# A change to a kernel

A Trainium2 kernel in raw Bass. Each change is traced through the code before it is run; then its result is given, and at the end why.

## The inputs

From the reference program:

~~~python
kernel_name = 'mk_conv_seq_d1_conv_nchw256_r2_398f8d'
_drawn_inputs = setup_inputs
def setup_inputs(seed: int=0):
    np.random.seed(seed)
    _w = jnp.asarray
    def _rec_inputs():
        import jax
        import jax.numpy as jnp
        _gk = jax.random.key(seed)
        x = -0.0002928 + 1 * jax.random.normal(jax.random.fold_in(_gk, 1), (4, 128, 32, 32), jnp.float32)
        return x
    x = _rec_inputs()
    def _L0_conv_setup():
        import jax, jax.numpy as jnp
        import numpy as np
        EPS = 1e-05
        N_GROUPS = 4
        key = jax.random.key(seed)
        ks = jax.random.split(key, 4)
        B, C, H, W = (4, 128, 32, 32)
        x = jax.random.normal(ks[0], (B, C, H, W), dtype=jnp.float32)
        gn_gamma = jnp.ones((C,), dtype=jnp.float32)
        gn_beta = jnp.zeros((C,), dtype=jnp.float32)
        w_qkv = jax.random.normal(ks[1], (3 * C, C), dtype=jnp.float32) / np.sqrt(C)
        b_qkv = jnp.zeros((3 * C,), dtype=jnp.float32)
        w_out = jax.random.normal(ks[2], (C, C), dtype=jnp.float32) / np.sqrt(C)
        b_out = jnp.zeros((C,), dtype=jnp.float32)
        return {'x': x, 'gn_gamma': gn_gamma, 'gn_beta': gn_beta, 'w_qkv': w_qkv, 'b_qkv': b_qkv, 'w_out': w_out, 'b_out': b_out}
    _L0_conv_all = _L0_conv_setup()
    _L0_conv_in = {k: v for k, v in _L0_conv_all.items() if k in ('gn_gamma', 'gn_beta', 'w_qkv', 'b_qkv', 'w_out', 'b_out')}
    del _L0_conv_all
    return {'x': x, 'L0_conv_gn_gamma': _L0_conv_in['gn_gamma'], 'L0_conv_gn_beta': _L0_conv_in['gn_beta'], 'L0_conv_w_qkv': _L0_conv_in['w_qkv'], 'L0_conv_b_qkv': _L0_conv_in['b_qkv'], 'L0_conv_w_out': _L0_conv_in['w_out'], 'L0_conv_b_out': _L0_conv_in['b_out']}
def setup_inputs(seed=0):
    import zlib
    import numpy as np
    out = dict(_drawn_inputs(seed))
    spreads = {'L0_conv_gn_gamma': (1.0, 0.2),
     'L0_conv_gn_beta': (0.0, 0.1),
     'L0_conv_b_qkv': (0.0, 0.1),
     'L0_conv_b_out': (0.0, 0.1)}
    factors = {}
    for name, (base, spread) in spreads.items():
        noise = np.random.default_rng([zlib.crc32(name.encode()), seed]).standard_normal(out[name].shape)
        drawn = base * np.exp(spread * noise) if base else spread * noise
        out[name] = jnp.asarray(drawn.astype(out[name].dtype))
    for name, factor in factors.items():
        out[name] = (out[name] * factor).astype(out[name].dtype)
    return out
~~~

## The kernel

This version passes the check below.

~~~python
import concourse.bass as bass
from concourse import mybir
from contextlib import ExitStack
def attention_kernel(nc, x, vectors, weights, out):
    fp32 = mybir.dt.float32
    fp32r = mybir.dt.float32r
    ALU = mybir.AluOpType
    ACT = mybir.ActivationFunctionType
    AX = mybir.AxisListType
    BATCHES, C, H, W = x.shape
    N = H * W
    GROUPS = 4
    CG = C // GROUPS
    EPS = 1e-5
    SCALE = float(C) ** -0.5
    HALF = 512
    HALVES = N // HALF
    BLOCKS = N // 128
    QB = HALF // 128
    KB = HALF // 128
    PAIR = BLOCKS // QB
    PJ = 6
    K0, Q0, K1, Q1, VA, VB = range(PJ)
    RING = 4
    x_v = x.rearrange("b c h w -> b c (h w)")
    out_v = out.rearrange("b c h w -> b c (h w)")
    ctx = ExitStack()
    with ctx:
        def sb(name, shape, dt=fp32):
            return ctx.enter_context(nc.sbuf_tensor(name, shape, dt))
        def ps(name, shape):
            return ctx.enter_context(nc.psum_tensor(name, shape, fp32))
        def sem(name):
            return ctx.enter_context(nc.semaphore(name))
        xs = sb("xs", [C, BATCHES * N])
        vecs = sb("vecs", [C, 6])
        GAMMA, BETA, BQ, BK, BV, BOUT = (vecs[:, i:i + 1] for i in range(6))
        ws = sb("ws", [128, 4, C])
        WQ_T, WK_T, WV, WOUT_T = (ws[:, i, :] for i in range(4))
        blank = sb("blank", [128, 128])
        ident = sb("ident", [128, 128])
        group_mean = sb("group_mean", [128, 128])
        minus_mean = sb("minus_mean", [128, 128])
        minus_half = sb("minus_half", [128, BATCHES])
        centring = sb("centring", [128, 128])
        wq_hi, wq_lo = sb("wq_hi", [C, C], fp32r), sb("wq_lo", [C, C], fp32r)
        wk_hi, wk_lo = sb("wk_hi", [C, C], fp32r), sb("wk_lo", [C, C], fp32r)
        wv_out = sb("wv_out", [C, C])
        bq_scaled = sb("bq_scaled", [C, 1])
        out_bias = sb("out_bias", [C, 1])
        stats = sb("stats", [C, BATCHES * HALVES, 6])
        mean_var = sb("mean_var", [C, BATCHES, 2])
        spread = sb("spread", [C, BATCHES])
        var_eps = sb("var_eps", [C, BATCHES])
        rstd = sb("rstd", [C, BATCHES])
        norm_a = sb("norm_a", [C, BATCHES])
        norm_b = sb("norm_b", [C, BATCHES])
        y = sb("y", [C, N])
        y_hi, y_lo = sb("y_hi", [C, N], fp32r), sb("y_lo", [C, N], fp32r)
        y_keys = sb("y_keys", [C, N])
        q_hi, q_lo = sb("q_hi", [C, N], fp32r), sb("q_lo", [C, N], fp32r)
        k_hi, k_lo = sb("k_hi", [C, 2 * N], fp32r), sb("k_lo", [C, 2 * N], fp32r)
        v_hi, v_lo = sb("v_hi", [128, N], fp32r), sb("v_lo", [128, N], fp32r)
        neg_max = sb("neg_max", [128, BLOCKS])
        row_sum = sb("row_sum", [128, BLOCKS])
        inv_sum = sb("inv_sum", [128, BLOCKS])
        probs = sb("probs", [128, RING, N])
        pt_hi = sb("pt_hi", [128, 2, BLOCKS, HALF], fp32r)
        pt_lo = sb("pt_lo", [128, 2, BLOCKS, HALF], fp32r)
        result = sb("result", [C, 2, HALF])
        scores = ps("scores", [128, 2, N])
        turned = ps("turned", [128, 2, HALF])
        mixed = ps("mixed", [C, HALF])
        projected = ps("projected", [128, HALF])
        FIRST_BANK = (projected, mixed, turned[:, 0, :], turned[:, 1, :])
        SECOND_SUMS = scores[:, 1, HALF:N]
        DEV, MINUS_MEAN, VARIANCE = 0, 8, 16
        s_x = [sem(f"x_loaded{b}") for b in range(BATCHES)]
        s_x_half = sem("second_half_of_first_x_loaded")
        s_w = sem("weights_loaded")
        s_vecs = sem("vectors_loaded")
        s_blank = sem("blank_made")
        s_const = sem("constants_made")
        s_step = sem("dve_step")
        s_means = sem("channel_means_ready")
        s_gmean = sem("group_means_ready")
        s_spread = sem("channel_spreads_ready")
        s_gvar = sem("group_variances_ready")
        s_var_eps = sem("variance_eps_ready")
        s_rstd = sem("rstd_ready")
        s_norm = sem("norm_ready")
        s_w_hi = sem("weight_heads_ready")
        s_w_lo = sem("weight_tails_ready")
        s_wv = sem("folded_weights_ready")
        s_wv_out = sem("folded_weights_taken")
        s_y = sem("y_ready")
        s_y_0a = sem("first_y_left_half_ready")
        s_y_0b = sem("first_y_right_half_ready")
        s_y_hi_0 = sem("first_y_head_half_ready")
        s_y_lo_0a = sem("first_y_tail_left_half_ready")
        s_y_lo_0b = sem("first_y_tail_right_half_ready")
        s_y_hi = sem("y_head_ready")
        s_y_lo = sem("y_tail_ready")
        s_y_keys = sem("y_keys_ready")
        s_pj = sem("projected_ready")
        s_pj_hi = sem("projection_head_ready")
        s_pj_lo = sem("projection_tail_ready")
        s_scores = sem("scores_ready")
        s_max = sem("max_ready")
        s_exp = sem("exp_ready")
        s_inv = sem("inv_sum_ready")
        s_probs = sem("probs_normalised")
        s_turned = sem("probs_turned")
        s_pt_hi = sem("turned_head_ready")
        s_pt_lo = sem("turned_tail_ready")
        s_mixed = sem("mixed_chunk_done")
        s_result = sem("result_ready")
        s_stored = [sem("stored_even"), sem("stored_odd")]
        s_pool = sem("pool_go")
        block_ctx = ctx.enter_context(nc.Block())
        def wait(eng, s, value):
            if isinstance(value, int) and value <= 0:
                return
            eng.wait_ge(s, value)
        @block_ctx.sync
        def _(sp):
            sp.dma_start(xs[:, 0:HALF], x_v[0, :, 0:HALF]).then_inc(s_x[0], 16)
            sp.dma_start(ws[:, :, :], weights.rearrange("p (t c) -> p t c", t=4)).then_inc(s_w, 16)
            for b in range(1, BATCHES):
                sp.dma_start(xs[:, b * N:(b + 1) * N], x_v[b]).then_inc(s_x[b], 16)
            def store(b, g):
                sp.wait_ge(s_result, PAIR_GROUPS * b + g + 1)
                sp.dma_start(out_v[b, :, g * HALF:(g + 1) * HALF] if isinstance(b, int) else
                             out_v[bass.ds(b, 1), :, g * HALF:(g + 1) * HALF].rearrange("b c n -> (b c) n"),
                             result[:, g, :]).then_inc(s_stored[g], 16)
            with sp.Fori(0, BATCHES) as b:
                for g in range(PAIR_GROUPS):
                    store(b, g)
            for g in range(PAIR_GROUPS):
                sp.wait_ge(s_stored[g], 16 * BATCHES)
        @block_ctx.gpsimd
        def _(pool):
            pool.memset(ident[:, :], 0.0).then_inc(s_const, 1)
            pool.memset(group_mean[:, :], 0.0).then_inc(s_const, 1)
            pool.memset(minus_half[:, :], -0.5).then_inc(s_const, 1)
            pool.wait_ge(s_const, 3)
            pool.affine_select(out=ident[:, :], in_=ident[:, :], compare_op=ALU.not_equal, fill=1.0,
                               base=0, pattern=[[-1, 128]], channel_multiplier=1).then_inc(s_const, 1)
            for g in range(GROUPS):
                pool.wait_ge(s_const, 4 + g)
                pool.memset(group_mean[g * CG:(g + 1) * CG, g * CG:(g + 1) * CG], 1.0 / CG).then_inc(s_const, 1)
            pool.wait_ge(s_const, 4 + GROUPS)
            pool.tensor_tensor(centring[:, :], ident[:, :], group_mean[:, :], ALU.subtract).then_inc(s_const, 1)
            pool.tensor_scalar(minus_mean[:, :], group_mean[:, :], -1.0, None, ALU.mult).then_inc(s_const, 1)
            def rstd_of(lo, hi, n):
                pool.wait_ge(s_var_eps, n)
                pool.tensor_tensor(rstd[:, lo:hi], var_eps[:, lo:hi], minus_half[:, lo:hi],
                                   ALU.pow).then_inc(s_rstd, 1)
            def normalised_second():
                pool.wait_ge(s_norm, 2)
                pool.wait_ge(s_y_lo_0a, 1)
                pool.wait_ge(s_y_lo_0b, 1)
                pool.wait_ge(s_y_keys, 1)
                pool.tensor_scalar(y[:, :], xs[:, N:2 * N], norm_a[:, 1:2], norm_b[:, 1:2],
                                   ALU.mult, ALU.add).then_inc(s_y, 1)
            def y_tail(c):
                pool.wait_ge(s_y, c)
                pool.wait_ge(s_y_hi, c)
                pool.tensor_tensor(y_lo[:, :], y[:, :], y_hi[:, :].bitcast(fp32),
                                   ALU.subtract).then_inc(s_y_lo, 1)
            def normalise(b, i):
                pool.wait_ge(s_inv, BLOCKS * b + i + 1)
                pool.sem_inc(s_pool, 1)
                pool.tensor_scalar(probs[:, i % RING, :], probs[:, i % RING, :], inv_sum[:, i:i + 1], 1.0,
                                   ALU.mult, ALU.mult).then_inc(s_probs, 1)
            rstd_of(0, 1, 1)
            right = slice(HALF, N)
            pool.wait_ge(s_norm, 1)
            pool.tensor_scalar(y[:, right], xs[:, right], norm_a[:, 0:1], norm_b[:, 0:1],
                               ALU.mult, ALU.add).then_inc(s_y_0b, 1)
            pool.wait_ge(s_y_0b, 1)
            pool.wait_ge(s_y_hi_0, 2)
            pool.tensor_tensor(y_lo[:, right], y[:, right], y_hi[:, right].bitcast(fp32),
                               ALU.subtract).then_inc(s_y_lo_0b, 1)
            rstd_of(1, 2, 2)
            normalised_second()
            normalise(0, 0)
            normalise(0, 1)
            y_tail(1)
            def steps(b, lo, hi, last=False, first=False):
                for i in range(lo, hi):
                    if i == 3 and not first:
                        y_tail(b + 1)
                    if i + 2 < BLOCKS:
                        normalise(b, i + 2)
                    elif not last:
                        normalise(b + 1, i + 2 - BLOCKS)
                    if first and i == 2:
                        rstd_of(2, BATCHES, 3)
            steps(0, 0, QB, first=True)
            with pool.Fori(0, BATCHES - 1) as b:
                steps(b, QB, BLOCKS)
                steps(b + 1, 0, QB)
            steps(BATCHES - 1, QB, BLOCKS, last=True)
        @block_ctx.scalar
        def _(act):
            act.dma_start(xs[:, HALF:N], x_v[0, :, HALF:N]).then_inc(s_x_half, 16)
            act.dma_start(vecs[:, :], vectors).then_inc(s_vecs, 16)
            def y_head(c):
                act.wait_ge(s_y, c)
                act.wait_ge(s_pj, PJ * c - PJ + Q1 + 1)
                act.activation(y_hi[:, :], y[:, :], ACT.Copy).then_inc(s_y_hi, 1)
            def keep_y(c):
                if isinstance(c, int):
                    act.wait_ge(s_y_0a, 1)
                    act.wait_ge(s_y_0b, 1)
                else:
                    act.wait_ge(s_y, c)
                if not isinstance(c, int) or c >= 1:
                    act.wait_ge(s_pj, PJ * c)
                act.activation(y_keys[:, :], y[:, :], ACT.Copy).then_inc(s_y_keys, 1)
            def projection_head(c, p, bank=projected):
                act.wait_ge(s_pj, PJ * c + p + 1)
                bank = bank[:, 0:HALF]
                if p in (K0, K1):
                    half = bass.ds(c % 2 * N + (p - K0) // 2 * HALF, HALF)
                    act.activation(k_hi[:, half], bank, ACT.Identity, bias=BK).then_inc(s_pj_hi, 1)
                elif p in (Q0, Q1):
                    half = bass.ds((p - Q0) // 2 * HALF, HALF)
                    act.activation(q_hi[:, half], bank, ACT.Identity,
                                   bias=bq_scaled[:, :]).then_inc(s_pj_hi, 1)
                else:
                    half = bass.ds((p - VA) * HALF, HALF)
                    act.activation(v_hi[:, half], bank, ACT.Copy).then_inc(s_pj_hi, 1)
            def exponentials(b, i):
                act.wait_ge(s_max, BLOCKS * b + i + 1)
                wait(act, s_turned, 2 * (BLOCKS * b + i - RING + 1))
                act.activation(probs[:, i % RING, :], scores[:, i % 2, :], ACT.Exp,
                               bias=neg_max[:, i:i + 1], accum_out=row_sum[:, i:i + 1]).then_inc(s_exp, 1)
            def turned_heads(b, i):
                g = i // QB
                if i % QB == 0:
                    wait(act, s_mixed, QB * (PAIR_GROUPS * b + g - 1))
                for j in range(2):
                    act.wait_ge(s_turned, 2 * (BLOCKS * b + i) + j + 1)
                    act.activation(pt_hi[:, g, j * KB:(j + 1) * KB, i % QB * 128:(i % QB + 1) * 128],
                                   turned[:, j, :].rearrange("p (k n) -> p k n", k=KB),
                                   ACT.Copy).then_inc(s_pt_hi, 1)
            act.wait_ge(s_w, 16)
            act.activation(wq_hi[:, :], WQ_T, ACT.Copy, scale=SCALE).then_inc(s_w_hi, 1)
            act.activation(wk_hi[:, :], WK_T, ACT.Copy).then_inc(s_w_hi, 1)
            act.wait_ge(s_norm, 1)
            for h in range(HALVES):
                half = slice(h * HALF, (h + 1) * HALF)
                act.activation(y_hi[:, half], xs[:, half], ACT.Identity, scale=norm_a[:, 0:1],
                               bias=norm_b[:, 0:1]).then_inc(s_y_hi_0, 1)
            act.wait_ge(s_w_lo, 3)
            for p in (K0, Q0, K1, Q1):
                projection_head(0, p, FIRST_BANK[p])
            keep_y(0)
            exponentials(0, 0)
            y_head(1)
            exponentials(0, 1)
            def steps(b, lo, hi, last=False, first=False):
                for i in range(lo, hi):
                    if i == 4:
                        projection_head(b, VB)
                    if i in (5, 6) and not last:
                        projection_head(b + 1, {5: Q0, 6: K1}[i])
                    turned_heads(b, i)
                    if i == 2:
                        projection_head(b, VA)
                    if i in (4, 7) and not last:
                        projection_head(b + 1, {4: K0, 7: Q1}[i])
                    if i + 2 < BLOCKS:
                        exponentials(b, i + 2)
                    elif not last:
                        exponentials(b + 1, i + 2 - BLOCKS)
                    if i == 2 and not first:
                        y_head(b + 1)
                    if i == 4 and not last:
                        keep_y(b + 1)
            steps(0, 0, QB, first=True)
            with act.Fori(0, BATCHES - 1) as b:
                steps(b, QB, BLOCKS)
                steps(b + 1, 0, QB)
            steps(BATCHES - 1, QB, BLOCKS, last=True)
        @block_ctx.vector
        def _(dve):
            steps_done = [0]
            def step(ins):
                steps_done[0] += 1
                ins.then_inc(s_step, 1)
            def own_steps():
                dve.wait_ge(s_step, steps_done[0])
            def half_stats(b, h):
                if b > 0:
                    dve.wait_ge(s_x[b], 16)
                else:
                    dve.wait_ge((s_x[0], s_x_half)[h], 16)
                step(dve.bn_stats(stats[:, b * HALVES + h, :],
                                  xs[:, b * N + h * HALF:b * N + (h + 1) * HALF]))
            def channel_stats(lo, hi):
                own_steps()
                for b in range(lo, hi):
                    mm = dve.bn_aggr(mean_var[:, b, :], stats[:, b * HALVES:(b + 1) * HALVES, :]
                                     .rearrange("p a k -> p (a k)"))
                    mm.then_inc(s_means, 1)
            def channel_spreads(lo, hi, matmuls, sums):
                dve.wait_ge(s_gmean, matmuls)
                for b in range(lo, hi):
                    deviation = sums[:, DEV + b:DEV + b + 1]
                    mm = dve.scalar_tensor_tensor(out=spread[:, b:b + 1], in0=deviation, scalar=deviation,
                                                  in1=mean_var[:, b, 1:2], op0=ALU.mult, op1=ALU.add)
                    mm.then_inc(s_spread, 1)
            def variances(lo, hi, n, sums):
                dve.wait_ge(s_gvar, n)
                dve.tensor_scalar(var_eps[:, lo:hi], sums[:, VARIANCE + lo:VARIANCE + hi], EPS, None,
                                  ALU.add).then_inc(s_var_eps, 1)
            def coefficients(lo, hi, n, minus_means):
                dve.wait_ge(s_rstd, n)
                step(dve.tensor_scalar(norm_a[:, lo:hi], rstd[:, lo:hi], GAMMA, None, ALU.mult))
                own_steps()
                for b in range(lo, hi):
                    mm = dve.scalar_tensor_tensor(out=norm_b[:, b:b + 1], in0=minus_means[:, MINUS_MEAN + b:MINUS_MEAN + b + 1], scalar=norm_a[:, b:b + 1],
                                                  in1=BETA, op0=ALU.mult, op1=ALU.add)
                    if b == hi - 1:
                        mm.then_inc(s_norm, 1)
                    else:
                        step(mm)
            def normalised(c, source):
                dve.wait_ge(s_y_lo, c - 1)
                dve.wait_ge(s_y_keys, c)
                dve.tensor_scalar(y[:, :], xs[:, bass.ds(source * N, N)], norm_a[:, bass.ds(source, 1)],
                                  norm_b[:, bass.ds(source, 1)], ALU.mult, ALU.add).then_inc(s_y, 1)
            def projection_tail(c, p, bank=projected):
                dve.wait_ge(s_pj_hi, PJ * c + p + 1)
                bank = bank[:, 0:HALF]
                if p in (K0, K1):
                    half = bass.ds(c % 2 * N + (p - K0) // 2 * HALF, HALF)
                    dve.scalar_tensor_tensor(out=k_lo[:, half], in0=bank, scalar=BK,
                                             in1=k_hi[:, half].bitcast(fp32), op0=ALU.add,
                                             op1=ALU.subtract).then_inc(s_pj_lo, 1)
                elif p in (Q0, Q1):
                    half = bass.ds((p - Q0) // 2 * HALF, HALF)
                    dve.scalar_tensor_tensor(out=q_lo[:, half], in0=bank, scalar=bq_scaled[:, :],
                                             in1=q_hi[:, half].bitcast(fp32), op0=ALU.add,
                                             op1=ALU.subtract).then_inc(s_pj_lo, 1)
                else:
                    half = bass.ds((p - VA) * HALF, HALF)
                    dve.tensor_tensor(v_lo[:, half], bank, v_hi[:, half].bitcast(fp32),
                                      ALU.subtract).then_inc(s_pj_lo, 1)
            def maximum(b, i):
                dve.wait_ge(s_scores, BLOCKS * b + i + 1)
                dve.tensor_reduce(neg_max[:, i:i + 1], scores[:, i % 2, :], AX.X, ALU.max,
                                  negate=True).then_inc(s_max, 1)
            def inverse_sum(b, i):
                dve.wait_ge(s_exp, BLOCKS * b + i + 1)
                dve.reciprocal(inv_sum[:, i:i + 1], row_sum[:, i:i + 1]).then_inc(s_inv, 1)
            def turned_tails(b, i):
                g = i // QB
                for j in range(2):
                    dve.wait_ge(s_pt_hi, 2 * (BLOCKS * b + i) + j + 1)
                    at = (slice(None), g, slice(j * KB, (j + 1) * KB), slice(i % QB * 128, (i % QB + 1) * 128))
                    dve.tensor_tensor(pt_lo[at], turned[:, j, :].rearrange("p (k n) -> p k n", k=KB),
                                      pt_hi[at].bitcast(fp32), ALU.subtract).then_inc(s_pt_lo, 1)
            def results(b, g, bank=mixed):
                group = PAIR_GROUPS * b + g
                dve.wait_ge(s_mixed, QB * (group + 1))
                if not isinstance(b, int) or b >= 1:
                    dve.wait_ge(s_stored[g], 16 * b)
                dve.scalar_tensor_tensor(out=result[:, g, :], in0=bank[:, :], scalar=out_bias[:, :],
                                         in1=xs[:, bass.ds(b * N + g * HALF, HALF)], op0=ALU.add,
                                         op1=ALU.add).then_inc(s_result, 1)
            dve.memset(blank[:, :], 0.0).then_inc(s_blank, 1)
            half_stats(0, 0)
            half_stats(0, 1)
            channel_stats(0, 1)
            channel_spreads(0, 1, 1, projected)
            dve.wait_ge(s_w_hi, 1)
            dve.scalar_tensor_tensor(out=wq_lo[:, :], in0=WQ_T, scalar=SCALE,
                                     in1=wq_hi[:, :].bitcast(fp32), op0=ALU.mult,
                                     op1=ALU.subtract).then_inc(s_w_lo, 1)
            variances(0, 1, 1, projected)
            dve.wait_ge(s_w_hi, 2)
            dve.tensor_tensor(wk_lo[:, :], WK_T, wk_hi[:, :].bitcast(fp32),
                              ALU.subtract).then_inc(s_w_lo, 1)
            dve.wait_ge(s_vecs, 16)
            coefficients(0, 1, 1, mixed)
            left = slice(0, HALF)
            dve.wait_ge(s_norm, 1)
            dve.tensor_scalar(y[:, left], xs[:, left], norm_a[:, 0:1], norm_b[:, 0:1],
                              ALU.mult, ALU.add).then_inc(s_y_0a, 1)
            dve.tensor_scalar(bq_scaled[:, :], BQ, SCALE, None, ALU.mult).then_inc(s_w_lo, 1)
            dve.wait_ge(s_y_0a, 1)
            dve.wait_ge(s_y_hi_0, 1)
            dve.tensor_tensor(y_lo[:, left], y[:, left], y_hi[:, left].bitcast(fp32),
                              ALU.subtract).then_inc(s_y_lo_0a, 1)
            dve.wait_ge(s_wv, 1)
            dve.tensor_copy(wv_out[:, :], scores[:, 1, 0:C]).then_inc(s_wv_out, 1)
            dve.tensor_tensor(out_bias[:, :], scores[:, 1, C:C + 1], BOUT, ALU.add).then_inc(s_wv_out, 1)
            half_stats(1, 0)
            half_stats(1, 1)
            channel_stats(1, 2)
            channel_spreads(1, 2, 4, SECOND_SUMS)
            projection_tail(0, K0, FIRST_BANK[K0])
            projection_tail(0, Q0, FIRST_BANK[Q0])
            variances(1, 2, 2, SECOND_SUMS)
            projection_tail(0, K1, FIRST_BANK[K1])
            coefficients(1, 2, 2, SECOND_SUMS)
            maximum(0, 0)
            projection_tail(0, Q1, FIRST_BANK[Q1])
            half_stats(2, 0)
            inverse_sum(0, 0)
            maximum(0, 1)
            half_stats(2, 1)
            half_stats(3, 0)
            inverse_sum(0, 1)
            def steps(b, lo, hi, last=False, first=False):
                for i in range(lo, hi):
                    ahead = (b, i + 2) if i + 2 < BLOCKS else (b + 1, i + 2 - BLOCKS)
                    if i == 4:
                        projection_tail(b, VB)
                    if i == 6 and not last:
                        projection_tail(b + 1, K1)
                        turned_tails(b, i)
                    if i + 2 < BLOCKS or not last:
                        maximum(*ahead)
                    if i == 5 and not last:
                        projection_tail(b + 1, Q0)
                    if i != 6 or last:
                        turned_tails(b, i)
                    if i == 2:
                        projection_tail(b, VA)
                    if i == 4 and not last:
                        projection_tail(b + 1, K0)
                    if i + 2 < BLOCKS or not last:
                        inverse_sum(*ahead)
                    if i == 7:
                        results(b, 0)
                    if i == 7 and not last:
                        projection_tail(b + 1, Q1)
                    if first and i == 0:
                        half_stats(3, 1)
                        channel_stats(2, BATCHES)
                    if first and i == 1:
                        channel_spreads(2, BATCHES, 6, mixed)
                    if first and i == 2:
                        variances(2, BATCHES, 3, mixed)
                    if first and i == 3:
                        coefficients(2, BATCHES, 3, mixed)
                    if i == 2 and not first:
                        normalised(b + 1, (b + 1) % BATCHES)
                    if i == 3 and not first:
                        results(b - 1, 1)
            steps(0, 0, QB, first=True)
            with dve.Fori(0, BATCHES - 1) as b:
                steps(b, QB, BLOCKS)
                steps(b + 1, 0, QB)
            steps(BATCHES - 1, QB, BLOCKS, last=True)
            results(BATCHES - 1, 1, projected)
        @block_ctx.tensor
        def _(pe):
            def group_means(lo, hi, sums, minus_means):
                pe.wait_ge(s_means, hi)
                pe.matmul(sums[:, DEV + lo:DEV + hi], centring[:, :], mean_var[:, lo:hi, 0],
                          start=True, stop=True).then_inc(s_gmean, 1)
                pe.matmul(minus_means[:, MINUS_MEAN + lo:MINUS_MEAN + hi], minus_mean[:, :],
                          mean_var[:, lo:hi, 0], start=True, stop=True).then_inc(s_gmean, 1)
            def group_variances(lo, hi, sums):
                pe.wait_ge(s_spread, hi)
                pe.matmul(sums[:, VARIANCE + lo:VARIANCE + hi], group_mean[:, :], spread[:, lo:hi],
                          start=True, stop=True).then_inc(s_gvar, 1)
            def split_product(to, w_hi, w_lo, m_hi, m_lo):
                pe.matmul(to, w_hi, m_hi, start=True, stop=False)
                pe.matmul(to, w_hi, m_lo, start=False, stop=False)
                return pe.matmul(to, w_lo, m_hi, start=False, stop=True)
            def projection(c, p, bank=projected):
                if bank is projected:
                    wait(pe, s_pj_lo, PJ * c + p)
                if p == K0 and not isinstance(c, int):
                    pe.wait_ge(s_y_lo, c)
                if p in (K0, K1, Q0, Q1):
                    h = p // 2
                    w_hi, w_lo = (wk_hi, wk_lo) if p in (K0, K1) else (wq_hi, wq_lo)
                    half = slice(h * HALF, (h + 1) * HALF)
                    mm = split_product(bank[:, 0:HALF], w_hi[:, :], w_lo[:, :], y_hi[:, half], y_lo[:, half])
                else:
                    if p == VA:
                        pe.wait_ge(s_y_keys, c + 1)
                    for j in range(KB):
                        key = ((p - VA) * KB + j) * 128
                        mm = pe.matmul(projected[:, j * 128:(j + 1) * 128], y_keys[:, key:key + 128],
                                       wv_out[:, :], start=True, stop=True)
                mm.then_inc(s_pj, 1)
            def block_scores(b, i):
                if i == 0:
                    pe.wait_ge(s_pj_lo, PJ * b + K1 + 1)
                if i == QB:
                    pe.wait_ge(s_pj_lo, PJ * b + Q1 + 1)
                wait(pe, s_exp, BLOCKS * b + i - 1)
                query = slice(i * 128, (i + 1) * 128)
                keys = [bass.ds(b % 2 * N + h * HALF, HALF) for h in range(HALVES)]
                to = [scores[:, i % 2, h * HALF:(h + 1) * HALF] for h in range(HALVES)]
                for h in range(HALVES):
                    pe.matmul(to[h], q_hi[:, query], k_hi[:, keys[h]], start=True, stop=False)
                    pe.matmul(to[h], q_hi[:, query], k_lo[:, keys[h]], start=False, stop=False)
                for h in range(HALVES):
                    mm = pe.matmul(to[h], q_lo[:, query], k_hi[:, keys[h]], start=False, stop=True)
                mm.then_inc(s_scores, 1)
            def turn(b, i):
                pe.wait_ge(s_probs, BLOCKS * b + i + 1)
                for j in range(2):
                    wait(pe, s_pt_lo, 2 * (BLOCKS * b + i - 1) + j + 1)
                    for k in range(KB):
                        key = (j * KB + k) * 128
                        mm = pe.transpose(turned[:, j, k * 128:(k + 1) * 128],
                                          probs[:, i % RING, key:key + 128], ident[:, :])
                    mm.then_inc(s_turned, 1)
            def mix(b, g, chunk, bank=mixed):
                group = PAIR_GROUPS * b + g
                if chunk == 0 and bank is mixed:
                    wait(pe, s_result, group)
                    if not isinstance(b, int):
                        pe.wait_ge(s_norm, 3)
                if chunk % 2 == 0:
                    pe.wait_ge(s_pt_lo, 2 * (QB * group + QB - 1) + chunk // 2 + 1)
                    if g == 0:
                        pe.wait_ge(s_pj_lo, PJ * b + (VA, VB)[chunk // 2] + 1)
                for k in range(PAIR * chunk, PAIR * (chunk + 1)):
                    channels = slice(k * 128, (k + 1) * 128)
                    pe.matmul(bank[:, :], v_hi[:, channels], pt_hi[:, g, k, :], start=(k == 0), stop=False)
                    pe.matmul(bank[:, :], v_hi[:, channels], pt_lo[:, g, k, :], start=False, stop=False)
                    mm = pe.matmul(bank[:, :], v_lo[:, channels], pt_hi[:, g, k, :], start=False,
                                   stop=(k == BLOCKS - 1))
                mm.then_inc(s_mixed, 1)
            def keep_warm(count):
                for _ in range(count):
                    pe.matmul(scores[:, 0, 0:128], blank[:, :], blank[:, :], start=True, stop=True)
            pe.wait_ge(s_blank, 1)
            keep_warm(WARM[0])
            pe.wait_ge(s_const, 6 + GROUPS)
            group_means(0, 1, projected, mixed)
            keep_warm(WARM[1])
            group_variances(0, 1, projected)
            pe.wait_ge(s_w, 16)
            pe.wait_ge(s_vecs, 16)
            pe.matmul(scores[:, 1, 0:C], WV, WOUT_T, start=True, stop=True)
            pe.matmul(scores[:, 1, C:C + 1], WOUT_T, BV, start=True, stop=True).then_inc(s_wv, 1)
            keep_warm(WARM[2])
            pe.wait_ge(s_norm, 1)
            pe.wait_ge(s_w_lo, 2)
            halves = [slice(h * HALF, (h + 1) * HALF) for h in range(HALVES)]
            to = [bank[:, 0:HALF] for bank in FIRST_BANK]
            def head_products(p, w_hi, w_lo):
                pe.matmul(to[p], w_hi[:, :], y_hi[:, halves[p // 2]], start=True, stop=False)
                pe.matmul(to[p], w_lo[:, :], y_hi[:, halves[p // 2]], start=False, stop=False)
            def tail_product(p, w_hi):
                pe.matmul(to[p], w_hi[:, :], y_lo[:, halves[p // 2]], start=False, stop=True).then_inc(s_pj, 1)
            pe.wait_ge(s_y_hi_0, 1)
            head_products(K0, wk_hi, wk_lo)
            head_products(Q0, wq_hi, wq_lo)
            pe.wait_ge(s_y_lo_0a, 1)
            tail_product(K0, wk_hi)
            tail_product(Q0, wq_hi)
            pe.wait_ge(s_y_hi_0, 2)
            head_products(K1, wk_hi, wk_lo)
            pe.wait_ge(s_y_lo_0b, 1)
            tail_product(K1, wk_hi)
            pe.wait_ge(s_wv_out, 2)
            group_means(1, 2, SECOND_SUMS, SECOND_SUMS)
            head_products(Q1, wq_hi, wq_lo)
            tail_product(Q1, wq_hi)
            group_variances(1, 2, SECOND_SUMS)
            to = [scores[:, 0, half] for half in halves]
            query = slice(0, 128)
            pe.wait_ge(s_pj_hi, Q0 + 1)
            pe.matmul(to[0], q_hi[:, query], k_hi[:, halves[0]], start=True, stop=False)
            pe.wait_ge(s_pj_lo, K0 + 1)
            pe.matmul(to[0], q_hi[:, query], k_lo[:, halves[0]], start=False, stop=False)
            pe.wait_ge(s_pj_hi, K1 + 1)
            pe.matmul(to[1], q_hi[:, query], k_hi[:, halves[1]], start=True, stop=False)
            pe.wait_ge(s_pj_lo, Q0 + 1)
            pe.matmul(to[0], q_lo[:, query], k_hi[:, halves[0]], start=False, stop=True)
            pe.matmul(to[1], q_lo[:, query], k_hi[:, halves[1]], start=False, stop=False)
            pe.wait_ge(s_pj_lo, K1 + 1)
            pe.matmul(to[1], q_hi[:, query], k_lo[:, halves[1]], start=False, stop=True).then_inc(s_scores, 1)
            pe.wait_ge(s_norm, 2)
            block_scores(0, 1)
            def steps(b, lo, hi, last=False, first=False):
                for i in range(lo, hi):
                    scored = (b, i + 2) if i + 2 < BLOCKS else (b + 1, i + 2 - BLOCKS)
                    ahead = i + 2 < BLOCKS or not last
                    if i == 6 and not last:
                        projection(b + 1, K1)
                    elif ahead:
                        block_scores(*scored)
                    if i == 5 and not last:
                        projection(b + 1, Q0)
                    turn(b, i)
                    if first and i == 1:
                        group_means(2, BATCHES, mixed, mixed)
                    if first and i == 2:
                        group_variances(2, BATCHES, mixed)
                    if i == 2:
                        projection(b, VA)
                    if i in (4, 7) and not last:
                        projection(b + 1, {4: K0, 7: Q1}[i])
                    if i >= QB:
                        mix(b, 0, i - QB)
                    elif not first:
                        mix(b - 1, 1, i)
                    if i == 6 and ahead:
                        block_scores(*scored)
                    if i == 3:
                        projection(b, VB)
            steps(0, 0, QB, first=True)
            with pe.Fori(0, BATCHES - 1) as b:
                steps(b, QB, BLOCKS)
                steps(b + 1, 0, QB)
            steps(BATCHES - 1, QB, BLOCKS, last=True)
            for chunk in range(QB):
                mix(BATCHES - 1, 1, chunk, projected)
WARM = (9, 3, 6)
PAIR_GROUPS = 2
_N = 'L0_conv_'
def kernel(**inputs):
    import numpy as _np
    import concourse.bacc as _bacc
    from concourse import mybir as _mybir
    from concourse.bass_utils import run_bass_kernel_spmd as _run
    x = _np.ascontiguousarray(inputs['x'])
    c = x.shape[1]
    wq, wk, wv = _np.asarray(inputs[_N + 'w_qkv']).reshape(3, c, c)
    bq, bk, bv = _np.asarray(inputs[_N + 'b_qkv']).reshape(3, c)
    vectors = _np.ascontiguousarray(_np.stack(
        [inputs[_N + 'gn_gamma'], inputs[_N + 'gn_beta'], bq, bk, bv, inputs[_N + 'b_out']], axis=1))
    weights = _np.ascontiguousarray(_np.concatenate(
        [wq.T, wk.T, wv, _np.asarray(inputs[_N + 'w_out']).T], axis=1))
    nc = _bacc.Bacc("TRN2", target_bir_lowering=False, num_devices=1)
    arrays, args = {}, []
    for name, a in (("x", x), ("vectors", vectors), ("weights", weights)):
        arrays[f"in_{name}_dram"] = a
        args.append(nc.dram_tensor(f"in_{name}_dram", a.shape, _mybir.dt.from_np(a.dtype), kind="ExternalInput").ap())
    args.append(nc.dram_tensor("out_0_dram", x.shape, _mybir.dt.float32, kind="ExternalOutput").ap())
    attention_kernel(nc, *args)
    r = _run(nc, [arrays], core_ids=[0])
    return r.results[0]["out_0_dram"]
~~~

## The check

Each version is built for the chip and then run in the instruction-level simulator with its race detector on. The run must end, and the outputs must be finite and agree with the reference within bounds. A version can fail by a data race, a semaphore race, a deadlock, NaN or inf, wrong values, a read of memory that it has not written, or a refusal by the build. The simulator fills memory that was never written with NaN and refuses most reads of bytes that still belong to an earlier tile.

## Change 1, to the kernel above

~~~diff
--- before.py
+++ after.py
@@ -73,7 +73,6 @@
         mixed = ps("mixed", [C, HALF])
         projected = ps("projected", [128, HALF])
         FIRST_BANK = (projected, mixed, turned[:, 0, :], turned[:, 1, :])
-        SECOND_SUMS = scores[:, 1, HALF:N]
         DEV, MINUS_MEAN, VARIANCE = 0, 8, 16
         s_x = [sem(f"x_loaded{b}") for b in range(BATCHES)]
         s_x_half = sem("second_half_of_first_x_loaded")
@@ -163,10 +162,11 @@
                 pool.wait_ge(s_y_keys, 1)
                 pool.tensor_scalar(y[:, :], xs[:, N:2 * N], norm_a[:, 1:2], norm_b[:, 1:2],
                                    ALU.mult, ALU.add).then_inc(s_y, 1)
-            def y_tail(c):
+            def y_tail(c, h):
+                half = slice(h * HALF, (h + 1) * HALF)
                 pool.wait_ge(s_y, c)
                 pool.wait_ge(s_y_hi, c)
-                pool.tensor_tensor(y_lo[:, :], y[:, :], y_hi[:, :].bitcast(fp32),
+                pool.tensor_tensor(y_lo[:, half], y[:, half], y_hi[:, half].bitcast(fp32),
                                    ALU.subtract).then_inc(s_y_lo, 1)
             def normalise(b, i):
                 pool.wait_ge(s_inv, BLOCKS * b + i + 1)
@@ -183,20 +183,23 @@
             pool.tensor_tensor(y_lo[:, right], y[:, right], y_hi[:, right].bitcast(fp32),
                                ALU.subtract).then_inc(s_y_lo_0b, 1)
             rstd_of(1, 2, 2)
-            normalised_second()
             normalise(0, 0)
             normalise(0, 1)
-            y_tail(1)
+            normalised_second()
             def steps(b, lo, hi, last=False, first=False):
                 for i in range(lo, hi):
                     if i == 3 and not first:
-                        y_tail(b + 1)
+                        y_tail(b + 1, 0)
                     if i + 2 < BLOCKS:
                         normalise(b, i + 2)
                     elif not last:
                         normalise(b + 1, i + 2 - BLOCKS)
                     if first and i == 2:
-                        rstd_of(2, BATCHES, 3)
+                        y_tail(1, 0)
+                    if i == 3:
+                        y_tail(b + 1, 1)
+                        if first:
+                            rstd_of(2, BATCHES, 3)
             steps(0, 0, QB, first=True)
             with pool.Fori(0, BATCHES - 1) as b:
                 steps(b, QB, BLOCKS)
@@ -259,7 +262,6 @@
                 projection_head(0, p, FIRST_BANK[p])
             keep_y(0)
             exponentials(0, 0)
-            y_head(1)
             exponentials(0, 1)
             def steps(b, lo, hi, last=False, first=False):
                 for i in range(lo, hi):
@@ -276,7 +278,7 @@
                         exponentials(b, i + 2)
                     elif not last:
                         exponentials(b + 1, i + 2 - BLOCKS)
-                    if i == 2 and not first:
+                    if i == (1 if first else 2):
                         y_head(b + 1)
                     if i == 4 and not last:
                         keep_y(b + 1)
@@ -319,6 +321,7 @@
                                   ALU.add).then_inc(s_var_eps, 1)
             def coefficients(lo, hi, n, minus_means):
                 dve.wait_ge(s_rstd, n)
+                dve.wait_ge(s_gmean, 2 * n)
                 step(dve.tensor_scalar(norm_a[:, lo:hi], rstd[:, lo:hi], GAMMA, None, ALU.mult))
                 own_steps()
                 for b in range(lo, hi):
@@ -329,7 +332,7 @@
                     else:
                         step(mm)
             def normalised(c, source):
-                dve.wait_ge(s_y_lo, c - 1)
+                dve.wait_ge(s_y_lo, HALVES * (c - 1))
                 dve.wait_ge(s_y_keys, c)
                 dve.tensor_scalar(y[:, :], xs[:, bass.ds(source * N, N)], norm_a[:, bass.ds(source, 1)],
                                   norm_b[:, bass.ds(source, 1)], ALU.mult, ALU.add).then_inc(s_y, 1)
@@ -402,20 +405,18 @@
             half_stats(1, 0)
             half_stats(1, 1)
             channel_stats(1, 2)
-            channel_spreads(1, 2, 4, SECOND_SUMS)
             projection_tail(0, K0, FIRST_BANK[K0])
             projection_tail(0, Q0, FIRST_BANK[Q0])
-            variances(1, 2, 2, SECOND_SUMS)
             projection_tail(0, K1, FIRST_BANK[K1])
-            coefficients(1, 2, 2, SECOND_SUMS)
+            channel_spreads(1, 2, 4, mixed)
             maximum(0, 0)
+            maximum(0, 1)
+            variances(1, 2, 2, mixed)
+            inverse_sum(0, 0)
             projection_tail(0, Q1, FIRST_BANK[Q1])
+            inverse_sum(0, 1)
             half_stats(2, 0)
-            inverse_sum(0, 0)
-            maximum(0, 1)
-            half_stats(2, 1)
-            half_stats(3, 0)
-            inverse_sum(0, 1)
+            coefficients(1, 2, 2, mixed)
             def steps(b, lo, hi, last=False, first=False):
                 for i in range(lo, hi):
                     ahead = (b, i + 2) if i + 2 < BLOCKS else (b + 1, i + 2 - BLOCKS)
@@ -441,6 +442,8 @@
                     if i == 7 and not last:
                         projection_tail(b + 1, Q1)
                     if first and i == 0:
+                        half_stats(2, 1)
+                        half_stats(3, 0)
                         half_stats(3, 1)
                         channel_stats(2, BATCHES)
                     if first and i == 1:
@@ -461,12 +464,15 @@
             results(BATCHES - 1, 1, projected)
         @block_ctx.tensor
         def _(pe):
-            def group_means(lo, hi, sums, minus_means):
+            def minus_group_means(lo, hi, minus_means):
+                pe.matmul(minus_means[:, MINUS_MEAN + lo:MINUS_MEAN + hi], minus_mean[:, :],
+                          mean_var[:, lo:hi, 0], start=True, stop=True).then_inc(s_gmean, 1)
+            def group_means(lo, hi, sums, minus_means=None):
                 pe.wait_ge(s_means, hi)
                 pe.matmul(sums[:, DEV + lo:DEV + hi], centring[:, :], mean_var[:, lo:hi, 0],
                           start=True, stop=True).then_inc(s_gmean, 1)
-                pe.matmul(minus_means[:, MINUS_MEAN + lo:MINUS_MEAN + hi], minus_mean[:, :],
-                          mean_var[:, lo:hi, 0], start=True, stop=True).then_inc(s_gmean, 1)
+                if minus_means is not None:
+                    minus_group_means(lo, hi, minus_means)
             def group_variances(lo, hi, sums):
                 pe.wait_ge(s_spread, hi)
                 pe.matmul(sums[:, VARIANCE + lo:VARIANCE + hi], group_mean[:, :], spread[:, lo:hi],
@@ -478,8 +484,8 @@
             def projection(c, p, bank=projected):
                 if bank is projected:
                     wait(pe, s_pj_lo, PJ * c + p)
-                if p == K0 and not isinstance(c, int):
-                    pe.wait_ge(s_y_lo, c)
+                if p in (K0, K1):
+                    pe.wait_ge(s_y_lo, HALVES * (c - 1) + p // 2 + 1)
                 if p in (K0, K1, Q0, Q1):
                     h = p // 2
                     w_hi, w_lo = (wk_hi, wk_lo) if p in (K0, K1) else (wq_hi, wq_lo)
@@ -540,9 +546,10 @@
             pe.wait_ge(s_blank, 1)
             keep_warm(WARM[0])
             pe.wait_ge(s_const, 6 + GROUPS)
-            group_means(0, 1, projected, mixed)
+            group_means(0, 1, projected)
             keep_warm(WARM[1])
             group_variances(0, 1, projected)
+            minus_group_means(0, 1, mixed)
             pe.wait_ge(s_w, 16)
             pe.wait_ge(s_vecs, 16)
             pe.matmul(scores[:, 1, 0:C], WV, WOUT_T, start=True, stop=True)
@@ -567,11 +574,8 @@
             head_products(K1, wk_hi, wk_lo)
             pe.wait_ge(s_y_lo_0b, 1)
             tail_product(K1, wk_hi)
-            pe.wait_ge(s_wv_out, 2)
-            group_means(1, 2, SECOND_SUMS, SECOND_SUMS)
             head_products(Q1, wq_hi, wq_lo)
             tail_product(Q1, wq_hi)
-            group_variances(1, 2, SECOND_SUMS)
             to = [scores[:, 0, half] for half in halves]
             query = slice(0, 128)
             pe.wait_ge(s_pj_hi, Q0 + 1)
@@ -583,10 +587,12 @@
             pe.wait_ge(s_pj_lo, Q0 + 1)
             pe.matmul(to[0], q_lo[:, query], k_hi[:, halves[0]], start=False, stop=True)
             pe.matmul(to[1], q_lo[:, query], k_hi[:, halves[1]], start=False, stop=False)
+            group_means(1, 2, mixed, mixed)
             pe.wait_ge(s_pj_lo, K1 + 1)
             pe.matmul(to[1], q_hi[:, query], k_lo[:, halves[1]], start=False, stop=True).then_inc(s_scores, 1)
-            pe.wait_ge(s_norm, 2)
+            pe.wait_ge(s_wv_out, 2)
             block_scores(0, 1)
+            group_variances(1, 2, mixed)
             def steps(b, lo, hi, last=False, first=False):
                 for i in range(lo, hi):
                     scored = (b, i + 2) if i + 2 < BLOCKS else (b + 1, i + 2 - BLOCKS)
@@ -599,6 +605,7 @@
                         projection(b + 1, Q0)
                     turn(b, i)
                     if first and i == 1:
+                        pe.wait_ge(s_norm, 2)
                         group_means(2, BATCHES, mixed, mixed)
                     if first and i == 2:
                         group_variances(2, BATCHES, mixed)
@@ -621,7 +628,7 @@
             steps(BATCHES - 1, QB, BLOCKS, last=True)
             for chunk in range(QB):
                 mix(BATCHES - 1, 1, chunk, projected)
-WARM = (9, 3, 6)
+WARM = (10, 2, 6)
 PAIR_GROUPS = 2
 _N = 'L0_conv_'
 def kernel(**inputs):
~~~

### Trace

1. The diff, in order.
- `SECOND_SUMS` (a half of `scores[:, 1]`) goes away.
- Pool `y_tail` is split in halves, so `s_y_lo` rises by 2 per batch.
- Pool: `normalised_second` moves behind `normalise(0,0)` and `normalise(0,1)`. `y_tail(1,0)` sits at i=2 and `y_tail(1,1)` at i=3. `rstd_of(2,…)` moves to i=3.
- Scalar: `y_head(1)` moves to first-steps i=1.
- Vector: `coefficients` gains `s_gmean >= 2*n`, and `normalised` waits `HALVES*(c-1)`.
- Vector prologue is reordered; batch 1's sums go to `mixed`; `projection_tail(0, Q1)` now follows `inverse_sum(0, 0)`; two `half_stats` move to i=0.
- Tensor: `minus_group_means` is separate, `projection` waits per half on `s_y_lo`, batch 1's matmuls move to `mixed`, and the waits on `s_wv_out` and `s_norm` 2 move. `WARM` changes.

2. Is the `s_gmean` count consistent? Batch 0 gives 1 (DEV in `projected`), then 2 (`mixed`). Batch 1 gives 3 and 4, batches 2-3 give 5 and 6. `channel_spreads` waits 1, 4, 6 and `coefficients` waits 2, 4, 6. The added wait covers the late minus-mean matmul. `mean_var` was written before `s_means` 1, which the tensor queue waited for in `group_means`. Counts agree.

3. Is `mixed` free for batch 1's sums? It is `FIRST_BANK[1]`, the Q0 product. ScalarE reads it in `projection_head(0, Q0)`, VectorE in `projection_tail(0, Q0)`. `group_means(1, 2, mixed, mixed)` follows `pe.wait_ge(s_pj_lo, Q0 + 1)`, value 2, and that tail itself waited for `s_pj_hi` 2. Both readers are done. `group_variances(1,2,mixed)` waits `s_spread` 2, after the spread read. The next write, `group_means(2, …)`, follows the added `pe.wait_ge(s_norm, 2)`, which `coefficients(1,2)` raises after reading columns 9 and 17. A `start=True` matmul clears bits and not data (the Trainium skill, page "PSUM — Partial Sum Buffer"), so columns 1 and 9 survive.

4. `scores[:, 1]` holds the folded weights until VectorE copies them. `pe.wait_ge(s_wv_out, 2)` still stands directly before `block_scores(0, 1)`, and nothing earlier writes that half now. That closes.

5. `s_y_lo` values. c=1: the two tails give 1 and 2; `projection(1,K0)` waits 2*0+0+1=1 and K1 waits 2. c=2: waits 3 and 4. c=3: 5 and 6. `normalised(c)` waits 2, 4, 6 for c=2, 3, 4, both halves of the previous y. Q0 reads half 0 after K0's wait and Q1 reads half 1 after K1's. Overwriting `y_lo` for c needs `s_y_hi` c, which needs `s_pj` 6c-2, all four products of c-1. Closed.

6. Does `y_head(1)` still precede its users? ScalarE i=1 waits `s_y` 1 from `normalised_second`, which needs `s_norm` 2. Pool reaches that after `s_inv` 2. VectorE raises `s_inv` 2, then `half_stats(2,0)`, then `coefficients`, whose `s_rstd` 2 comes from a Pool instruction placed before `normalise(0,0)`. No cycle. The old y was read by `keep_y(0)` and both first tails, all waited for.

7. Is there a cycle in the rest of the prologue? VectorE: tails K0, Q0, K1, then `s_gmean` 4, given after `s_pj_lo` 2. `maximum(0,0)` needs `s_scores` 1, given after `s_pj_lo` 3. `maximum(0,1)` needs `block_scores(0,1)`, whose exp wait is 0. `variances` needs `s_gvar` 2, given after that block. The cycle is absent. For i=3, `rstd_of(2,…)` sits after `normalise(0,5)` (`s_inv` 6), and VectorE issues `inverse_sum(0,5)` before `coefficients(2,…)` in the same trip; it too proceeds. `own_steps` counts follow the VectorE program order.

8. What happens to the moved Q1 tail? `FIRST_BANK[Q1]` is index 3, `turned[:, 1, :]`. Its reader is `projection_tail(0, Q1, FIRST_BANK[Q1])`, reading 512 columns of that bank. The next writer is `turn(0, 0)` with j=1: `pe.transpose(turned[:, j, …])`. Which wait orders them?
 - `pe.wait_ge(s_probs, 1)`: raised by `normalise(0,0)`, which waited `s_inv` 1.
 - `s_inv` 1 is raised by `inverse_sum(0, 0)`. Before the change the Q1 tail stood ahead of it in VectorE order. Now the order is `inverse_sum(0, 0)`, then `projection_tail(0, Q1)`, then `inverse_sum(0, 1)`.
 - `wait(pe, s_pt_lo, 2*(0-1)+1+1)` is 0, so it is skipped.

9. Could an earlier tensor wait reach `s_pj_lo` 4? The prologue waits 1, 2, 3 only. `block_scores(0,1)` adds none, and `block_scores(0,2)` waits `s_exp` 1, which depends on `s_max` 1. `group_variances(1,2)` waits `s_spread` 2, ahead of the tail. The first wait for 4 is `block_scores(0,4)` (i == QB) in trip i=2, after `turn(0,0)` and `turn(0,1)`. ScalarE's Q1 head is ordered, since it precedes `exponentials(0,0)`; only the VectorE read is open.

10. The consequence: the VectorE read of `turned[:, 1, :]` and the TensorE write of the same bank and the same bytes have no ordering edge. On a typical timeline Pool's pass over 1024 columns probably lets the read end first, so values may be right, but that is duration and not a semaphore. The same skill page asks for PSUM to be semaphore-guarded by bank and quadrant. For j=0, `turned[:, 0, :]` held K1, and `s_pj_lo` 3 covers it.

11. The remaining places close by steps 2 to 7: no stale read, no cycle, no new illegal operand. The one open access is the Q1 tail against the first transposes into bank `turned[:, 1, :]`. It is present on every schedule as a missing edge, so the forecast is a data race reported by the detector; the residual doubt is a detector that looks only at actual overlap.

Verdict before the run: it fails with a data race (chance of passing: 10 in 100).

### Result

The version failed with a data race.

~~~text
PsumBankConflict: PSUM bank conflict (core 0): PE WRITE(turned) and the earlier DVE READ(turned) both use PSUM bank 5, partitions 0-31, and nothing orders them: the earlier instruction is DVE instruction #27 and engine PE is only synchronized with DVE instructions through #26.
Prior Instruction I-569 : DVE TensorScalarPtr wait:S[projection_head_ready]>=4 out=[dt.float32r@q_lo_set+512:[[1024, 128], [1, 512]]] in=[dt.float32@turned_set+512:[[1024, 128], [1, 512]], dt.float32@bq_scaled_set:[[1, 128], [1, 1]], dt.float32@q_hi_set+512:[[1024, 128], [1, 512]]] op0=AluOpType.add reverse0=False op1=AluOpType.subtract reverse1=False apply_transpose=False is_tensor_scalar_addr=False is_scalar_tensor_tensor=True is_tensor_tensor_scan=False negate_second_output=False  update:S[projection_tail_ready]++1
Current Instruction I-993 :  PE Matmult out=[dt.float32@turned_set+512:[[1024, 128], [1, 128]]] in=[dt.float32@ident_set:[[128, 128], [1, 128]], dt.float32@probs_set+512:[[4096, 128], [1, 128]]] start_tensor_calc=True stop_tensor_calc=True is_transpose=True tile_size=(128, 128) tile_position=(0, 0) 
~~~

## Trying a fix

Steps 8 to 10 found this: `I-569`, DVE #27, is `projection_tail(0, Q1)` reading bank 5, and `I-993` is the j=1 transpose of `turn(0, 0)`, covered only through #26. TensorE must wait for `s_pj_lo` 4 there, which keeps the new VectorE order.

~~~diff
--- before.py
+++ after.py
@@ -604,4 +604,6 @@
                     if i == 5 and not last:
                         projection(b + 1, Q0)
+                    if first and i == 0:
+                        pe.wait_ge(s_pj_lo, Q1 + 1)
                     turn(b, i)
                     if first and i == 1:
~~~

The wait counts the Q1 tail itself, so its read of `turned[:, 1, :]` ends before any transpose. A deadlock is the new risk: that tail needs `s_pj_hi` 4 and, through `inverse_sum(0, 0)`, `s_exp` 1; the VectorE work ahead of it needs `s_gvar` 2, given before the steps. None needs `turn(0, 0)`. Batch 1's sums in `mixed` and the split `y_lo` counts look ordered, so only an overlooked second fault remains. Chance of passing: 91 in 100.

The patched version passed the check.

The pass confirms that the patch cures the race and brings no deadlock; the patched version was not run on a chip. The VectorE order of the change stays. The wait is wider than the fault: the j=0 transposes of `turn(0, 0)` also wait, although `s_pj_lo` 3 already covers their bank. "TensorE must wait for `s_pj_lo` 4 there" is too strong: moving the tail back before `inverse_sum(0, 0)` would restore the order.

## Why change 1 failed

The rule that decides the case is that accesses by two engines to one PSUM bank and quadrant need a semaphore order; it comes from the skill page on PSUM. In the kernel before the change, the Q1 tail stood before `inverse_sum(0, 0)`, so `s_inv` 1 covered it indirectly.

On a chip, an overlap would raise a collision error and spoil data by the skill page. Whether #27 can last past Pool's pass over 1024 columns was not run; only timing protects it.

The trace in hindsight. The forecast before the first run was right and by the right cause. Steps 8 and 9 decided it. The result settles step 11's doubt about a detector that looks only at actual overlap: it reports the missing order.

Step 3 is false in "which `coefficients(1,2)` raises after reading columns 9 and 17": `coefficients` reads only column 9 of `mixed`, while column 17 is read by `variances(1, 2, 2, mixed)`, earlier on VectorE. The closure still holds through `s_norm` 2, since `s_rstd` 2 depends on that read.

Step 4 is false in "still stands directly before `block_scores(0, 1)`": before the change `pe.wait_ge(s_wv_out, 2)` stood before `group_means(1, 2, SECOND_SUMS, SECOND_SUMS)`, and the diff moves it to the place of `pe.wait_ge(s_norm, 2)`. The closure holds at the new place, since `block_scores(0, 1)` is the first later write of `scores[:, 1]`.

The patched version passed, so the check found no second fault behind the first.

To carry over. When a PSUM access is moved behind an instruction whose increment used to cover it indirectly, follow the next access by another engine to that bank and quadrant back through its waits, and check that some chain still ends at or after the moved access.
